# A change to a kernel

A Trainium2 kernel in raw Bass. Each change is traced through the code before it is run; then its result is given, and at the end why.

## The inputs

From the reference program:

~~~python
kernel_name = 'mk_prb_d1_jaxref_r8_b86ce2'
_drawn_inputs = setup_inputs
def setup_inputs(seed: int=0):
    np.random.seed(seed)
    _w = jnp.asarray
    def _L0_attn_setup():
        import jax, jax.numpy as jnp
        import numpy as np
        LN_EPS = 1e-05
        DENOM_EPS = 1e-06
        NUM_HEADS = 16
        def _layer_norm(x, gamma, beta):
            mu = jnp.mean(x, axis=-1, keepdims=True)
            var = jnp.mean(jnp.square(x - mu), axis=-1, keepdims=True)
            return (x - mu) * jax.lax.rsqrt(var + LN_EPS) * gamma + beta
        key = jax.random.key(seed)
        k1, k2, k3 = jax.random.split(key, 3)
        B, L, D = (4, 512, 128)
        x = jax.random.normal(k1, (B, L, D), dtype=jnp.float32)
        gamma = jnp.ones((D,), dtype=jnp.float32)
        beta = jnp.zeros((D,), dtype=jnp.float32)
        Wqkv = jax.random.normal(k2, (D, 3 * D), dtype=jnp.float32) / np.sqrt(D)
        Wout = jax.random.normal(k3, (D, D), dtype=jnp.float32) / np.sqrt(D)
        return {'x': x, 'gamma': gamma, 'beta': beta, 'Wqkv': Wqkv, 'Wout': Wout}
    _L0_attn_in = _L0_attn_setup()
    def _L0_ffn_setup():
        import jax, jax.numpy as jnp
        import numpy as np
        B, C, D = (2, 256, 128)
        I = 256
        E, K = (8, 2)
        CF = 1.25
        key = jax.random.key(seed)
        k1, k2, k3, k4 = jax.random.split(key, 4)
        scale = 0.02
        return {'hidden_states': jax.random.normal(k1, (B, C, D), jnp.float32), 'Wg': jax.random.normal(k2, (E, D), jnp.float32) * scale, 'W1': jax.random.normal(k3, (E, D, 2 * I), jnp.float32) * scale, 'W2': jax.random.normal(k4, (E, I, D), jnp.float32) * scale}
    _L0_ffn_in = _L0_ffn_setup()
    _d = {'L0_attn_x': _L0_attn_in['x'], 'L0_attn_gamma': _L0_attn_in['gamma'], 'L0_attn_beta': _L0_attn_in['beta'], 'L0_attn_Wqkv': _L0_attn_in['Wqkv'], 'L0_attn_Wout': _L0_attn_in['Wout'], 'L0_ffn_Wg': _L0_ffn_in['Wg'], 'L0_ffn_W1': _L0_ffn_in['W1'], 'L0_ffn_W2': _L0_ffn_in['W2']}
    _x0 = _d['L0_attn_x']
    _d['L0_attn_x'] = jax.random.normal(jax.random.fold_in(jax.random.key(seed), 1), (2, 1024, 128), dtype=_x0.dtype)
    del _x0
    return _d
def setup_inputs(seed=0):
    import zlib
    import numpy as np
    out = dict(_drawn_inputs(seed))
    spreads = {'L0_attn_gamma': (1.0, 0.6), 'L0_attn_beta': (0.0, 0.492)}
    factors = {'L0_ffn_Wg': 8.0, 'L0_ffn_W1': 8.0, 'L0_ffn_W2': 8.0}
    for name, (base, spread) in spreads.items():
        noise = np.random.default_rng([zlib.crc32(name.encode()), seed]).standard_normal(out[name].shape)
        drawn = base * np.exp(spread * noise) if base else spread * noise
        out[name] = jnp.asarray(drawn.astype(out[name].dtype))
    for name, factor in factors.items():
        out[name] = (out[name] * factor).astype(out[name].dtype)
    return out
~~~

## The kernel

This version passes the check below. Parts that the changes do not touch are left out, as marked.

~~~python
from contextlib import ExitStack
import concourse.bass as bass
from concourse import mybir
F32 = mybir.dt.float32
F32R = mybir.dt.float32r
F16 = mybir.dt.float16
BF16 = mybir.dt.bfloat16
I32 = mybir.dt.int32
ALU = mybir.AluOpType
ACT = mybir.ActivationFunctionType
AX = mybir.AxisListType
P = 128
LN_EPS = 1e-5
DENOM_EPS = 1e-6
HEADS = 16
TOP_K = 2
CAPACITY_FACTOR = 1.25
GROUP = 4
DENSE = 1
# ... lines 20 to 26 stand in the diff
DROPPED = 16384.0
PARTS = ((0, 3), (3, 2))
TOKEN, RANKS, GATES, ROW = 128, 129, 131, 136
def moe_attention_block(nc, x, gamma, beta, wqkv, wout, wg_t, w1, w2, out):
    B, L, D = x.shape
    N = B * L
    E, _, F2 = w1.shape
    F = F2 // 2
    T = N // P
    G = T // GROUP
    TB = L // P
    CAP = int(N * TOP_K * CAPACITY_FACTOR / E)
    ST = CAP // P
    R = E - DENSE
    RT = R * ST
    HD = D // HEADS
    FC = F // P
# ... lines 44 to 53 stand in the diff
    pieces = [[("queries", g)] for g in range(G)]
    for u in range(U + 2):
# ... lines 56 to 58 left out
    spots = [(s, c, i) for s in range(S) for c in range(FC) for i in range(2)]
# ... lines 60 to 62 left out
    sum_tiles, sums_with = [], {}
    def note_sum(name, tiles):
        sum_tiles.append(tiles)
        sums_with[name] = len(sum_tiles)
    for i in range(EARLY):
        for j in range(GROUP):
            note_sum(("early", i), (all_token_steps[i][1] + j,))
    for s in range(S):
        for c in range(FC):
            for i in range(2):
                for kind, u in pieces_at.get((s, c, i), []):
                    if kind == "projection":
                        note_sum((kind, u), (2 * u, 2 * u + 1))
# ... lines 76 to 92 stand in the diff
        def sem(name):
            return ctx.enter_context(nc.semaphore(name))
        xs = sb("xs", [P, T, D])
        acc = xs
        xa = sb("xa", [P, T, ROW])
        xn = xa[:, :, 0:D]
        xT_hi = sb("xT_hi", [P, N], F32R)
# ... lines 100 to 104 left out
        wqkv_sb = sb("wqkv_sb", [P, QKV])
# ... lines 106 to 108 left out
        wg_sb = sb("wg_sb", [P, E])
        gamma_sb = sb("gamma_sb", [P, 1])
        beta_sb = sb("beta_sb", [P, 1])
        bias = sb("bias", [P, QKV])
        ident = sb("ident", [P, P])
        earlier = sb("earlier", [P, P], BF16)
        ones_bf = sb("ones_bf", [P, P], BF16)
        head_block = sb("head_block", [P, D])
# ... lines 117 to 123 stand in the diff
        unused = sb("unused", [P, 1])
        stats = sb("stats", [P, T, 6])
# ... lines 126 to 132 left out
        rest = sb("rest", [P, T, E])
        eq = sb("eq", [P, T, E])
        chosen = sb("chosen", [P, TOP_K, T, E])
        top = [sb(f"top{k}", [P, T]) for k in range(TOP_K)]
        gap = sb("gap", [P, T])
        gap_exp = sb("gap_exp", [P, T])
        gate_sum = sb("gate_sum", [P, T])
        gate0 = sb("gate0", [P, T])
        assigned = sb("assigned", [P, T, E], BF16)
        kept = sb("kept", [P, T])
        slot_all = sb("slot_all", [P, T, E])
        drop = sb("drop", [P, T, E])
        picked = sb("picked", [P, TOP_K, T, E])
        slot = sb("slot", [P, TOP_K, T])
        slot_i = sb("slot_i", [P, TOP_K, T], I32)
        no_slot = sb("no_slot", [P, TOP_K, T])
        gate_dense = sb("gate_dense", [P, T])
# ... lines 150 to 155 stand in the diff
        y_early = sb("y_early", [P, EARLY, GROUP * P])
        gelu = [sb(f"gelu{i}", [P, GROUP * P]) for i in range(2)]
        hid = [sb(f"hid{i}", [P, FC, GROUP * P]) for i in range(2)]
        pre = sb("pre", [P, T, 2 * D])
        wqkv_g, beta_cols = (pre[:, 0:2, :].rearrange("p t n -> p (t n)")[:, a:b] for a, b in ((0, QKV), (QKV, QKV + P)))
        xT = pre[:, T // 2:T, :].rearrange("p t n -> p (t n)")
        val = sb("val", [P, T, D + 2])
        expo = sb("expo", [P, T, 2 * D])
        qT = sb("qT", [P, N])
        state = [sb(f"state{b}", [P, KVW]) for b in range(B)]
        den = sb("den", [P, 2, HEADS])
        den_inv = sb("den_inv", [P, 2, HEADS])
        att = [sb(f"att{i}", [P, 2, D]) for i in range(2)]
# ... lines 169 to 178 stand in the diff
        w2_in = [sem(f"w2_in{i}") for i in range(2)]
        vacant_stored = sem("vacant_stored")
# ... lines 181 to 188 stand in the diff
        zeros_ready = sem("zeros_ready")
        const_ready = sem("const_ready")
        pool_step = sem("pool_step")
        dve_step = sem("dve_step")
# ... lines 193 to 197 left out
        xn_act_ready = sem("xn_act_ready")
# ... lines 199 to 202 left out
        xT_ready = sem("xT_ready")
        wsmall_ready = sem("wsmall_ready")
        logits_ready = sem("logits_ready")
# ... lines 206 to 209 left out
        gap_ready = sem("gap_ready")
        gap_exp_ready = sem("gap_exp_ready")
# ... lines 212 to 217 stand in the diff
        var2_ready = sem("var2_ready")
        std2_ready = sem("std2_ready")
# ... lines 220 to 237 left out
        early_y = sem("early_y")
        xg_raw = sem("xg_raw")
# ... lines 240 to 245 stand in the diff
        down_done = sem("down_done")
        y_evac = sem("y_evac")
        acc_added = sem("acc_added")
        block = ctx.enter_context(nc.Block())
        @block.sync
        def _(sp):
            for g in range(G):
                sp.dma_start(xs[:, g * GROUP:(g + 1) * GROUP, :],
                             x_tiles[:, g * GROUP:(g + 1) * GROUP, :]).then_inc(x_in[g], 16)
            def load_w1(i):
                sp.dma_start(w1_raw[:, 2 * i:2 * i + 2, :],
                             w1[2 * i:2 * i + 2].rearrange("e p n -> p e n")).then_inc(w1_in[i], 16)
# ... lines 258 to 284 stand in the diff
        @block.gpsimd
        def _(pool):
            count = [0]
            def link(ins):
                count[0] += 1
                ins.then_inc(pool_step, 1)
                pool.wait_ge(pool_step, count[0])
            link(nc.gpsimd.memset(ident[:], 0.0))
# ... lines 293 to 303 stand in the diff
                                    base=0, pattern=[[1, P]], channel_multiplier=-1)
            nc.gpsimd.memset(ones_bf[:], 1.0)
            nc.gpsimd.iota(rank[:], pattern=[[0, T], [-1, E]], base=E, channel_multiplier=0,
                           allow_small_or_imprecise_dtypes=True)
            nc.gpsimd.iota(no_slot[:], pattern=[[N, TOP_K], [P, T]], base=R * CAP, channel_multiplier=1,
                           allow_small_or_imprecise_dtypes=True)
            link(nc.gpsimd.memset(first_slot[:], DROPPED))
            nc.gpsimd.iota(first_slot[:, :, DENSE:E], pattern=[[0, T], [CAP, R]], base=0,
                           channel_multiplier=0, allow_small_or_imprecise_dtypes=True).then_inc(const_ready, 1)
            link(nc.gpsimd.memset(head_cols[:], 1.0))
            link(nc.gpsimd.affine_select(out=head_cols[:], in_=head_cols[:], compare_op=ALU.is_ge, fill=0.0,
                                         base=0, pattern=[[-HD, HEADS]], channel_multiplier=1))
            link(nc.gpsimd.affine_select(out=head_cols[:], in_=head_cols[:], compare_op=ALU.is_ge, fill=0.0,
                                         base=HD - 1, pattern=[[HD, HEADS]], channel_multiplier=-1))
            nc.gpsimd.tensor_copy(head_block[:, :].rearrange("p (h c) -> p h c", h=HEADS),
                                  head_cols[:, :].unsqueeze(2).broadcast_to((P, HEADS, HD))).then_inc(const_ready, 1)
            pool.wait_ge(w1_hi_ready, 1)
            nc.gpsimd.tensor_tensor(w1_lo[:, 0, :], w1_raw[:, 0, :], w1_hi[:, 0, :].bitcast(F32),
                                    ALU.subtract).then_inc(w1_first_ready, 1)
            pool.wait_ge(xT_hi_ready, 1)
# ... lines 324 to 348 stand in the diff
            act.dma_start(wg_sb[:, :], wg_t).then_inc(small_in, 16)
            act.dma_start(gamma_sb[:, :], gamma).then_inc(small_in, 16)
            act.dma_start(beta_sb[:, :], beta).then_inc(small_in, 16)
            act.dma_start(wout_sb[:, :], wout).then_inc(small_in, 16)
            def root(g):
                act.wait_ge(mv_ready, g + 1)
                nc.scalar.activation(std1[:, g * GROUP:(g + 1) * GROUP], mv[:, g * GROUP:(g + 1) * GROUP, 1],
                                     ACT.Sqrt, bias=eps[:, 0:1]).then_inc(std1_ready, 1)
            def normalise(g):
                act.wait_ge(nmi_ready, g + 1)
                for t in range(g * GROUP + 2, (g + 1) * GROUP):
                    ins = nc.scalar.activation(xn[:, t, :], xs[:, t, :], ACT.Identity, scale=inv1[:, t:t + 1],
                                               bias=nmi[:, t:t + 1])
                ins.then_inc(xn_act_ready, 1)
            def transposed(g):
                act.wait_ge(xT_raw, g + 1)
                nc.scalar.activation(xT[:, g * 512:(g + 1) * 512], bank_x[g % 2][:, :],
                                     ACT.Copy).then_inc(xT_ready, 1)
            def upper_transposed(g):
                act.wait_ge(xT_ready, g + 1)
                nc.scalar.activation(xT_hi[:, g * 512:(g + 1) * 512], xT[:, g * 512:(g + 1) * 512],
                                     ACT.Copy).then_inc(xT_hi_ready, 1)
            def upper_w1(e):
                act.wait_ge(w1_in[e // 2], 16)
                nc.scalar.activation(w1_hi[:, e, :], w1_raw[:, e, :], ACT.Copy).then_inc(w1_hi_ready, 1)
# ... lines 374 to 381 left out
            root(3)
            normalise(2)
# ... lines 384 to 402 stand in the diff
                    if i >= 1:
                        act.wait_ge(early_hid, FC * (i - 1) + c + 1)
                    nc.scalar.activation(gelu[c][:, :], bank_h[2 * c][:, :], ACT.Gelu).then_inc(early_gelu, 1)
            nc.scalar.activation(unused[:, :], eps[:, :], ACT.Exp)
            act.wait_ge(inv2_ready, 1)
            def scaled_values(t):
                nc.scalar.activation(val[:, t, 0:D], bank_h[t % 4][:, 2 * D:QKV], ACT.Copy,
                                     scale=inv2[:, t:t + 1]).then_inc(val_ready, 1)
            def early_evacuate(i):
                act.wait_ge(early_down, i + 1)
                nc.scalar.activation(y_early[:, i, :], bank_x[i][:, :], ACT.Copy).then_inc(early_y, 1)
            early_evacuate(0)
            for u in range(U):
                act.wait_ge(pre_ready, 2 * u + 2)
                nc.scalar.activation(expo[:, 2 * u:2 * u + 2, :], pre[:, 2 * u:2 * u + 2, :], ACT.Exp,
                                     bias=minus_one[:, 0:1]).then_inc(exp_ready, 1)
# ... lines 419 to 477 left out
        def _(dve):
            count = [0]
            def link(ins):
                count[0] += 1
                ins.then_inc(dve_step, 1)
                dve.wait_ge(dve_step, count[0])
# ... lines 484 to 494 left out
            def normalise(g):
# ... lines 496 to 503 left out
                ins.then_inc(xn_ready, 1)
# ... lines 505 to 510 left out
            nc.vector.tensor_copy(beta_cols, beta_sb[:, 0:1].broadcast_to((P, P))).then_inc(wsmall_ready, 1)
# ... lines 512 to 514 left out
            link(nc.vector.tensor_tensor(var2[:, :], mv[:, :, 1], inv1[:, :], ALU.mult))
            nc.vector.tensor_tensor(var2[:, :], var2[:, :], inv1[:, :], ALU.mult).then_inc(var2_ready, 1)
            def first_sum(g):
                dve.wait_ge(xn_ready, g + 1)
# ... lines 519 to 568 stand in the diff
                                        xT_hi[:, g * 512:(g + 1) * 512].bitcast(F32),
                                        ALU.subtract).then_inc(xT_late_ready, 1)
            def lower_w1(e):
                dve.wait_ge(w1_hi_ready, e + 1)
                nc.vector.tensor_tensor(w1_lo[:, e, :], w1_raw[:, e, :], w1_hi[:, e, :].bitcast(F32),
                                        ALU.subtract).then_inc(w1_lo_ready, 1)
            def early_hidden(i):
                for c in range(FC):
# ... lines 577 to 584 stand in the diff
            link(nc.vector.tensor_tensor(gate_part[:, :], chosen[:, 1, :, 0], xa[:, :, GATES + 1], ALU.mult))
            link(nc.vector.tensor_tensor(gate_dense[:, :], gate_dense[:, :], gate_part[:, :], ALU.add))
            link(nc.vector.tensor_tensor(gate_dense[:, :], gate_dense[:, :], kept[:, :], ALU.mult))
            early_hidden(1)
            def queries_keys(t):
                dve.wait_ge(qkv_raw, t + 1)
                nc.vector.scalar_tensor_tensor(pre[:, t, :], bank_h[t % 4][:, 0:2 * D], inv2[:, t:t + 1],
                                               bias[:, 0:2 * D], ALU.mult, ALU.add).then_inc(pre_ready, 1)
# ... lines 593 to 596 left out
            dve.wait_ge(bias_ready, 1)
# ... lines 598 to 604 left out
            def before_sum(tiles):
                if sums[0] == 0:
                    dve.wait_ge(acc_ready, G)
# ... lines 608 to 618 stand in the diff
                    dve.wait_ge(att_raw, u + 1)
                    both = bank_a[:, 0:2 * KVW].rearrange("p (t c) -> p t c", t=2)
                    link(nc.vector.tensor_scalar(den[:, :, :], both[:, :, D:KVW], DENOM_EPS, None, ALU.add))
                    link(nc.vector.reciprocal(den_inv[:, :, :], den[:, :, :]))
                    if u >= 2:
                        dve.wait_ge(attT_raw, u - 1)
                    nc.vector.tensor_tensor(
                        att[u % 2][:, :, :].rearrange("p t (h c) -> p t h c", h=HEADS),
                        both[:, :, 0:D].rearrange("p t (h c) -> p t h c", h=HEADS),
                        den_inv[:, :, :].unsqueeze(3).broadcast_to((P, 2, HEADS, HD)), ALU.mult).then_inc(att_ready, 1)
                elif kind == "projection":
                    dve.wait_ge(proj_raw, u + 1)
                    before_sum((2 * u, 2 * u + 1))
                    nc.vector.tensor_tensor(acc[:, 2 * u:2 * u + 2, :], acc[:, 2 * u:2 * u + 2, :],
                                            bank_x[0][:, 0:2 * D].rearrange("p (t d) -> p t d", t=2),
                                            ALU.add).then_inc(acc_added, 1)
            def add_early(i):
                _, t0, nt, _ = all_token_steps[i]
                dve.wait_ge(early_y, i + 1)
                for j in range(nt):
                    before_sum((t0 + j,))
                    nc.vector.scalar_tensor_tensor(
                        acc[:, t0 + j, :], y_early[:, i, j * D:(j + 1) * D], gate_dense[:, t0 + j:t0 + j + 1],
                        acc[:, t0 + j, :], ALU.mult, ALU.add).then_inc(acc_added, 1)
            def states():
                dve.wait_ge(const_ready, 2)
                dve.wait_ge(kv_added, B)
                for b in range(B):
# ... lines 647 to 650 left out
                    nc.vector.tensor_scalar(state[b][:, D:KVW], head_cols[:, :], kv[:, D:D + 1], None,
                                            ALU.mult).then_inc(state_ready, 1)
            def split_rows(s):
                r = steps[s][3]
                cols = steps[s][2] * P
                dve.wait_ge(xg_hi_ready, r + 1)
# ... lines 657 to 662 stand in the diff
                link(nc.vector.scalar_tensor_tensor(
                    gate_pair[:, first:first + ST, :], rows[:, first:first + ST, RANKS:RANKS + TOP_K], float(E - e),
                    rows[:, first:first + ST, GATES:GATES + TOP_K], ALU.is_equal, ALU.mult))
                nc.vector.tensor_reduce(gate_slot[:, first:first + ST], gate_pair[:, first:first + ST, :],
                                        AX.X, ALU.add).then_inc(gate_ready, 1)
            def add_dense(s):
                _, t0, nt, r = steps[s]
                if r is not None:
                    return
                dve.wait_ge(down_done, s + 1)
                for j in range(nt):
                    before_sum((t0 + j,))
                    nc.vector.scalar_tensor_tensor(
                        acc[:, t0 + j, :], bank_y[:, j * D:(j + 1) * D], gate_dense[:, t0 + j:t0 + j + 1],
                        acc[:, t0 + j, :], ALU.mult, ALU.add).then_inc(acc_added, 1)
# ... lines 678 to 680 left out
            for s in range(S):
                cols = steps[s][2] * P
                for c in range(FC):
# ... lines 684 to 689 left out
                    nc.vector.tensor_tensor(hid[s % 2][:, c, 0:cols], gelu[i % 2][:, 0:cols],
                                            bank_h[2 * c + 1][:, 0:cols], ALU.mult).then_inc(hid_ready, 1)
# ... lines 692 to 695 left out
                    if c == 0 and s + 1 < S and steps[s + 1][3] is not None:
# ... lines 697 to 707 stand in the diff
                (a_hi, a_lo), (b_hi, b_lo) = halves
# ... lines 709 to 713 left out
            def transpose_group(g):
                pe.wait_ge(xn_ready, g + 1)
                pe.wait_ge(xn_act_ready, g + 1)
                if g >= 2:
                    pe.wait_ge(xT_ready, g - 1)
                for j in range(GROUP):
                    ins = nc.tensor.transpose(bank_x[g % 2][:, j * P:(j + 1) * P], xn[:, g * GROUP + j, :],
                                              ident[:, :])
# ... lines 722 to 741 stand in the diff
            def wait_halves(g):
                if g == 0:
                    pe.wait_ge(xT_first_ready, 1)
                else:
                    pe.wait_ge(xT_late_ready, g)
            def qkv_tile(t):
                wait_halves(t // GROUP)
                if t >= 4:
                    pe.wait_ge(val_ready, t - 3)
                product(bank_h[t % 4][:, 0:QKV], (x_halves(t), (wqkv_hi[:, :], wqkv_lo[:, :]))).then_inc(qkv_raw, 1)
            def early_products(i):
                e, t0, _, _ = all_token_steps[i]
                pe.wait_ge(w1_first_ready, 1)
                wait_halves(t0 // GROUP)
                right = xT_hi[:, t0 * P:(t0 + GROUP) * P], xT_lo[:, t0 * P:(t0 + GROUP) * P]
                for c in range(FC):
# ... lines 758 to 763 stand in the diff
                    ins.then_inc(early_up, 1)
            def early_results(i):
                e = all_token_steps[i][0]
                pe.wait_ge(early_hid, FC * (i + 1))
                pe.wait_ge(w2_in[min(e // 2, 1)], 16)
                for j in range(GROUP):
                    for c in range(FC):
                        ins = nc.tensor.matmul(bank_x[i][:, j * D:(j + 1) * D], hid[i][:, c, j * P:(j + 1) * P],
# ... lines 772 to 786 stand in the diff
            pe.wait_ge(wsmall_ready, 2)
            pe.wait_ge(early_gelu, FC * EARLY)
            pe.wait_ge(early_hid, FC * EARLY)
# ... lines 790 to 796 stand in the diff
                                       start=(t % TB == 0), stop=(t % TB == TB - 1))
                if t % TB == TB - 1:
                    ins.then_inc(kv_added, 1)
            for t in range(T):
                if t == RESULTS_AT:
                    early_results(1)
                qkv_tile(t)
                if t >= KV_LAG:
                    kv_tile(t - KV_LAG)
            for t in range(T - KV_LAG, T):
                kv_tile(t)
            bank_x0_read = [(early_y, EARLY)]
            def attention_piece(kind, u):
                if kind == "queries":
                    if u >= 1:
                        pe.wait_ge(qT_ready, u)
                    else:
                        pe.wait_ge(early_y, EARLY)
                    for j in range(GROUP):
                        ins = nc.tensor.transpose(bank_x[1][:, j * P:(j + 1) * P], pre[:, u * GROUP + j, 0:D],
                                                  ident[:, :])
                    ins.then_inc(qT_raw, 1)
# ... lines 819 to 927 left out
~~~

## The check

Each version is built for the chip and then run in the instruction-level simulator with its race detector on. The run must end, and the outputs must be finite and agree with the reference within bounds. A version can fail by a data race, a semaphore race, a deadlock, NaN or inf, wrong values, a read of memory that it has not written, or a refusal by the build. The simulator fills memory that was never written with NaN and refuses most reads of bytes that still belong to an earlier tile.

## Change 1, to the kernel above

~~~diff
--- before.py
+++ after.py
@@ -20,7 +20,9 @@
 EARLY = 2
 KV_LAG = 4
 RESULTS_AT = 2
-PIECE_SPOTS = 6
+PIECE_SPOTS = 8
+HALVES = 2
+FRONT = 1
 W1_IN_QKV = {1: 1, 3: 2, 5: 3}
 W1_IN_STEP = {(0, 0): 4, (0, 1): 5, (1, 0): 6, (1, 1): 7}
 LOW_IN_STEP = {(0, 0): 1, (0, 1): 2, (1, 0): 3, (1, 1): 4, (3, 1): 5, (5, 1): 6, (7, 1): 7}
@@ -44,10 +46,13 @@
     QKV = 3 * D
     KVW = D + HEADS
     assert D == P and CAP % P == 0 and sum(n for _, n in PARTS) == ST and N <= 2048 and FC == 2
-    assert TOKEN == D and DENSE == 1 and R % 2 == 1
+    TH = T // HALVES
+    GH = G // HALVES
+    assert TOKEN == D and DENSE == 1
     routed_steps = [(e, j0, nj) for e in range(DENSE, E) for j0, nj in PARTS]
     all_token_steps = [(e, g * GROUP, GROUP, None) for e in range(DENSE) for g in range(G)]
-    steps = all_token_steps[EARLY:] + [(e, j0, nj, r) for r, (e, j0, nj) in enumerate(routed_steps)]
+    steps = all_token_steps[EARLY:EARLY + FRONT] + [(e, j0, nj, r) for r, (e, j0, nj) in enumerate(routed_steps)] \
+        + all_token_steps[EARLY + FRONT:]
     S = len(steps)
     step_of_routed = [s for s in range(S) if steps[s][3] is not None]
     U = T // 2
@@ -76,17 +81,24 @@
         if s >= 1 and steps[s - 1][3] is None:
             for j in range(GROUP):
                 note_sum(("step", s - 1), (steps[s - 1][1] + j,))
-    for side in (1, 0):
+    if steps[-1][3] is None:
+        for j in range(GROUP):
+            note_sum(("step", S - 1), (steps[-1][1] + j,))
+    for k in range(TOP_K):
         for g in range(G):
-            note_sum(("routed", side, g), tuple(range(g * GROUP, (g + 1) * GROUP)))
+            note_sum(("choice", k, g), tuple(range(g * GROUP, (g + 1) * GROUP)))
+    for g in range(G):
+        note_sum(("last", g), tuple(range(g * GROUP, (g + 1) * GROUP)))
     def earlier_sum(index, tiles):
         return max([i + 1 for i in range(index) if set(sum_tiles[i]) & set(tiles)], default=0)
     x_tiles = x.rearrange("b (t p) d -> p (b t) d", p=P)
     out_tiles = out.rearrange("b (t p) d -> p (b t) d", p=P)
     x_slots = nc.dram_tensor("x_slots", [R * CAP + TOP_K * N, ROW], F32).ap()
     x_slots_tiles = x_slots[0:R * CAP, :].rearrange("(r j p) w -> p r j w", p=P, j=ST)
-    y_sums = [nc.dram_tensor(f"y_sums{i}", [N + CAP, D], F32).ap() for i in range(2)]
-    y_sums_tiles = [y.rearrange("(t p) d -> p t d", p=P) for y in y_sums]
+    y_rows = nc.dram_tensor("y_rows", [TOP_K * N + 2 * CAP, D], F32).ap()
+    y_last = nc.dram_tensor("y_last", [TOP_K * N + 2 * CAP, D], F32).ap()
+    y_rows_tiles = y_rows[0:TOP_K * N, :].rearrange("(t p) d -> p t d", p=P)
+    y_last_tiles = y_last[0:N, :].rearrange("(t p) d -> p t d", p=P)
     with ExitStack() as ctx:
         def sb(name, shape, dt=F32):
             return ctx.enter_context(nc.sbuf_tensor(name, shape, dt))
@@ -117,7 +129,7 @@
         head_cols = sb("head_cols", [P, HEADS])
         first_slot = sb("first_slot", [P, T, E])
         rank = sb("rank", [P, T, E])
-        vacant = sb("vacant", [P, ST, ROW])
+        vacant = sb("vacant", [P, 2, ST, ROW])
         zeros = sb("zeros", [P, D])
         eps = sb("eps", [P, 1])
         minus_one = sb("minus_one", [P, 1])
@@ -150,6 +162,8 @@
         gate_part = sb("gate_part", [P, T])
         gate_pair = sb("gate_pair", [P, RT, TOP_K])
         gate_slot = sb("gate_slot", [P, RT])
+        choice_row = sb("choice_row", [P, RT])
+        target_i = sb("target_i", [P, RT], I32)
         rows = sb("rows", [P, RT, ROW])
         xg_hi = [sb(f"xg_hi{i}", [P, 3 * P], F32R) for i in range(2)]
         xg_lo = [sb(f"xg_lo{i}", [P, 3 * P], F32R) for i in range(2)]
@@ -169,10 +183,13 @@
         v_bias = [att[b][:, 0, :] for b in range(B)]
         attT = [sb(f"attT{i}", [P, 2 * P]) for i in range(2)]
         fetched = expo[:, :, :].rearrange("p (k h) c -> p k (h c)", k=2).rearrange("p k (t d) -> p k t d", d=D)
+        fetched_last = qT[:, :].rearrange("p (t d) -> p t d", d=D)
         bank_x = [ctx.enter_context(nc.psum_tensor(f"bank_x{i}", [P, 512], F32)) for i in range(2)]
         bank_h = [ctx.enter_context(nc.psum_tensor(f"bank_h{i}", [P, 512], F32)) for i in range(4)]
         bank_y = ctx.enter_context(nc.psum_tensor("bank_y", [P, 512], F32))
         bank_a = ctx.enter_context(nc.psum_tensor("bank_a", [P, 512], F32))
+        logit_bank = [bank[:, 384:384 + TH * E].rearrange("p (t e) -> p t e", e=E) for bank in (bank_y, bank_a)]
+        before_bank = [bank[:, 0:TH * E].rearrange("p (t e) -> p t e", e=E) for bank in (bank_h[3], bank_y)]
         x_in = [sem(f"x_in{g}") for g in range(G)]
         small_in = sem("small_in")
         w1_in = [sem(f"w1_in{i}") for i in range(E // 2)]
@@ -181,8 +198,10 @@
         zeros_stored = sem("zeros_stored")
         rows_out = sem("rows_out")
         rows_in = [sem(f"rows_in{e}") for e in range(R)]
-        y_added = [sem(f"y_added{i}") for i in range(2)]
-        fetched_in = [[sem(f"fetched_in{i}_{g}") for g in range(G)] for i in range(2)]
+        y_stored = sem("y_stored")
+        y_last_stored = sem("y_last_stored")
+        fetched_in = [[sem(f"fetched_in{k}_{g}") for g in range(G)] for k in range(TOP_K)]
+        last_in = [sem(f"last_in{g}") for g in range(G)]
         out_stored = sem("out_stored")
         ident_ready = sem("ident_ready")
         vacant_ready = sem("vacant_ready")
@@ -212,6 +231,7 @@
         assigned_ready = sem("assigned_ready")
         before_ready = sem("before_ready")
         slots_ready = sem("slots_ready")
+        kept_ready = sem("kept_ready")
         inv2_ready = sem("inv2_ready")
         bias_raw = sem("bias_raw")
         bias_ready = sem("bias_ready")
@@ -240,6 +260,7 @@
         xg_hi_ready = sem("xg_hi_ready")
         xg_lo_ready = sem("xg_lo_ready")
         gate_ready = sem("gate_ready")
+        target_ready = sem("target_ready")
         up_done = sem("up_done")
         gelu_ready = sem("gelu_ready")
         hid_ready = sem("hid_ready")
@@ -258,27 +279,34 @@
             load_w1(0)
             sp.dma_start(w2_sb[:, 0:2, :, :],
                          w2[0:2].rearrange("e (c p) d -> p e c d", p=P)).then_inc(w2_in[0], 16)
-            sp.wait_ge(vacant_ready, 1)
+            sp.wait_ge(vacant_ready, 2)
             for r in range(R):
-                sp.dma_start(x_slots_tiles[:, r, :, :], vacant[:, :, :]).then_inc(vacant_stored, 16)
+                sp.dma_start(x_slots_tiles[:, r, :, :], vacant[:, r % 2, :, :]).then_inc(vacant_stored, 16)
             for i in range(1, E // 2):
                 load_w1(i)
             sp.dma_start(w2_sb[:, 2:E, :, :],
                          w2[2:E].rearrange("e (c p) d -> p e c d", p=P)).then_inc(w2_in[1], 16)
             sp.wait_ge(zeros_ready, 1)
-            for i in range(2):
-                sp.dma_start(y_sums_tiles[i][:, :, :],
-                             zeros[:, :].unsqueeze(1).broadcast_to((P, T + ST, D))).then_inc(zeros_stored, 16)
+            for k in range(TOP_K):
+                sp.dma_start(y_rows_tiles[:, k * T:(k + 1) * T, :],
+                             zeros[:, :].unsqueeze(1).broadcast_to((P, T, D))).then_inc(zeros_stored, 16)
+            sp.dma_start(y_last_tiles[:, :, :],
+                         zeros[:, :].unsqueeze(1).broadcast_to((P, T, D))).then_inc(zeros_stored, 16)
             sp.wait_ge(rows_out, 16 * TOP_K * T)
             for r in range(R):
                 sp.dma_start(rows[:, r * ST:(r + 1) * ST, :], x_slots_tiles[:, r, :, :]).then_inc(rows_in[r], 16)
-            for i in (1, 0):
-                sp.wait_ge(y_added[i], 16 * ST * len(range(i, R, 2)))
+            sp.wait_ge(y_stored, 16 * ST * (R - 1))
+            for k in range(TOP_K):
                 for g in range(G):
-                    sp.dma_start(fetched[:, i, g * GROUP:(g + 1) * GROUP, :],
-                                 y_sums_tiles[i][:, g * GROUP:(g + 1) * GROUP, :]).then_inc(fetched_in[i][g], 16)
+                    sp.dma_start(fetched[:, k, g * GROUP:(g + 1) * GROUP, :],
+                                 y_rows_tiles[:, k * T + g * GROUP:k * T + (g + 1) * GROUP, :]
+                                 ).then_inc(fetched_in[k][g], 16)
+            sp.wait_ge(y_last_stored, 16 * ST)
             for g in range(G):
-                sp.wait_ge(acc_added, sums_with["routed", 0, g])
+                sp.dma_start(fetched_last[:, g * GROUP:(g + 1) * GROUP, :],
+                             y_last_tiles[:, g * GROUP:(g + 1) * GROUP, :]).then_inc(last_in[g], 16)
+            for g in range(G):
+                sp.wait_ge(acc_added, sums_with["last", g])
                 sp.dma_start(out_tiles[:, g * GROUP:(g + 1) * GROUP, :],
                              acc[:, g * GROUP:(g + 1) * GROUP, :]).then_inc(out_stored, 16)
             sp.wait_ge(out_stored, 16 * G)
@@ -293,11 +321,12 @@
             nc.gpsimd.affine_select(out=ident[:], in_=ident[:], compare_op=ALU.not_equal, fill=1.0,
                                     base=0, pattern=[[-1, P]], channel_multiplier=1).then_inc(ident_ready, 1)
             link(nc.gpsimd.memset(vacant[:], 0.0))
-            nc.gpsimd.iota(vacant[:, :, TOKEN:TOKEN + 1].bitcast(I32), pattern=[[P, ST], [0, 1]], base=N,
-                           channel_multiplier=1).then_inc(vacant_ready, 1)
+            for i in range(2):
+                nc.gpsimd.iota(vacant[:, i, :, TOKEN:TOKEN + 1], pattern=[[P, ST], [0, 1]], base=TOP_K * N + i * CAP,
+                               channel_multiplier=1, allow_small_or_imprecise_dtypes=True).then_inc(vacant_ready, 1)
             link(nc.gpsimd.memset(xa[:, :, D:ROW], 0.0))
-            nc.gpsimd.iota(xa[:, :, TOKEN:TOKEN + 1].bitcast(I32), pattern=[[P, T], [0, 1]], base=0,
-                           channel_multiplier=1)
+            nc.gpsimd.iota(xa[:, :, TOKEN:TOKEN + 1], pattern=[[P, T], [0, 1]], base=0,
+                           channel_multiplier=1, allow_small_or_imprecise_dtypes=True)
             nc.gpsimd.memset(zeros[:], 0.0).then_inc(zeros_ready, 1)
             link(nc.gpsimd.memset(earlier[:], 1.0))
             nc.gpsimd.affine_select(out=earlier[:], in_=earlier[:], compare_op=ALU.is_gt, fill=0.0,
@@ -324,25 +353,26 @@
             nc.gpsimd.tensor_tensor(xT_lo[:, 0:512], xT[:, 0:512], xT_hi[:, 0:512].bitcast(F32),
                                     ALU.subtract).then_inc(xT_first_ready, 1)
             pool.wait_ge(vacant_stored, 16 * R)
-            pool.wait_ge(xn_act_ready, G)
-            for k in range(TOP_K):
-                pool.wait_ge(slots_ready, k + 1)
-                for t in range(T):
-                    nc.gpsimd.indirect_dma_start(
-                        x_slots, bass.IndirectOffsetOnAxis(ap=slot_i[:, k, t:t + 1], axis=0), xa[:, t, :], None,
-                    ).then_inc(rows_out, 16)
-            pool.wait_ge(zeros_stored, 16 * 2)
+            for h in range(HALVES):
+                pool.wait_ge(xn_act_ready, (h + 1) * GH)
+                for k in range(TOP_K):
+                    pool.wait_ge(slots_ready, TOP_K * h + k + 1)
+                    for t in range(h * TH, (h + 1) * TH):
+                        nc.gpsimd.indirect_dma_start(
+                            x_slots, bass.IndirectOffsetOnAxis(ap=slot_i[:, k, t:t + 1], axis=0), xa[:, t, :], None,
+                        ).then_inc(rows_out, 16)
+            pool.wait_ge(zeros_stored, 16 * (TOP_K + 1))
             for r in range(R):
-                if r >= 2:
-                    pool.wait_ge(y_added[r % 2], 16 * ST * (r // 2))
+                if 2 <= r < R - 1:
+                    pool.wait_ge(y_stored, 16 * ST * (r - 1))
+                pool.wait_ge(target_ready, r + 1)
                 for i, (j0, nj) in enumerate(PARTS):
                     pool.wait_ge(y_evac, len(PARTS) * r + i + 1)
                     for n in range(r * ST + j0, r * ST + j0 + nj):
                         nc.gpsimd.indirect_dma_start(
-                            y_sums[r % 2],
-                            bass.IndirectOffsetOnAxis(ap=rows[:, n, TOKEN:TOKEN + 1].bitcast(I32), axis=0),
-                            rows[:, n, 0:D], None, compute_op=ALU.add,
-                        ).then_inc(y_added[r % 2], 16)
+                            y_rows if r < R - 1 else y_last,
+                            bass.IndirectOffsetOnAxis(ap=target_i[:, n:n + 1], axis=0), rows[:, n, 0:D], None,
+                        ).then_inc(y_stored if r < R - 1 else y_last_stored, 16)
         @block.scalar
         def _(act):
             act.dma_start(wqkv_sb[:, :], wqkv).then_inc(small_in, 16)
@@ -384,19 +414,23 @@
             transposed(1)
             normalise(3)
             transposed(2)
-            upper_w1(0)
             act.wait_ge(var2_ready, 1)
             nc.scalar.activation(std2[:, :], var2[:, :], ACT.Sqrt, bias=eps[:, 0:1]).then_inc(std2_ready, 1)
+            nc.scalar.activation(unused[:, :], eps[:, :], ACT.Exp)
+            transposed(3)
+            upper_w1(0)
             upper_transposed(0)
-            transposed(3)
-            nc.scalar.activation(unused[:, :], eps[:, :], ACT.Exp)
+            def gap_power(h):
+                act.wait_ge(gap_ready, h + 1)
+                nc.scalar.activation(gap_exp[:, h * TH:(h + 1) * TH], gap[:, h * TH:(h + 1) * TH],
+                                     ACT.Exp).then_inc(gap_exp_ready, 1)
+            gap_power(0)
             for g in range(1, G):
                 upper_transposed(g)
+            gap_power(1)
             act.wait_ge(bias_raw, 1)
             nc.scalar.activation(bias[:, 0:2 * D], bank_a[:, 0:2 * D], ACT.Copy, bias=1.0)
             nc.scalar.activation(bias[:, 2 * D:QKV], bank_a[:, 2 * D:QKV], ACT.Copy).then_inc(bias_ready, 1)
-            act.wait_ge(gap_ready, 1)
-            nc.scalar.activation(gap_exp[:, :], gap[:, :], ACT.Exp).then_inc(gap_exp_ready, 1)
             for i in range(EARLY):
                 for c in range(FC):
                     act.wait_ge(early_up, FC * i + c + 1)
@@ -519,50 +553,68 @@
                 dve.wait_ge(xn_act_ready, g + 1)
                 nc.vector.tensor_tensor(acc[:, g * GROUP:(g + 1) * GROUP, :], xs[:, g * GROUP:(g + 1) * GROUP, :],
                                         xn[:, g * GROUP:(g + 1) * GROUP, :], ALU.add).then_inc(acc_ready, 1)
-            for g in range(G - 1):
-                first_sum(g)
+            first_sum(0)
+            first_sum(1)
+            def of_half(ap, h):
+                return ap[:, h * TH:(h + 1) * TH]
+            def over_experts(ap):
+                return ap.unsqueeze(2).broadcast_to((P, TH, E))
+            def choose(h):
+                scores = logits = logit_bank[h]
+                for k in range(TOP_K):
+                    first = of_half(xa, h)[:, :, RANKS + k]
+                    link(nc.vector.tensor_reduce(of_half(top[k], h), scores, AX.X, ALU.max))
+                    if k == 1:
+                        nc.vector.tensor_tensor(of_half(gap, h), of_half(top[1], h), of_half(top[0], h),
+                                                ALU.subtract).then_inc(gap_ready, 1)
+                    link(nc.vector.tensor_tensor(of_half(eq, h), scores, over_experts(of_half(top[k], h)), ALU.is_equal))
+                    link(nc.vector.tensor_tensor(of_half(eq, h), of_half(eq, h), of_half(rank, h), ALU.mult))
+                    link(nc.vector.tensor_reduce(first, of_half(eq, h), AX.X, ALU.max))
+                    link(nc.vector.tensor_tensor(of_half(chosen[:, k, :, :], h), of_half(eq, h), over_experts(first),
+                                                 ALU.is_equal))
+                    if k == 0:
+                        link(nc.vector.scalar_tensor_tensor(of_half(rest, h), of_half(chosen[:, 0, :, :], h), -3e38, logits,
+                                                            ALU.mult, ALU.add))
+                        scores = of_half(rest, h)
+                nc.vector.tensor_tensor(of_half(assigned, h), of_half(chosen[:, 0, :, :], h),
+                                        of_half(chosen[:, 1, :, :], h), ALU.add).then_inc(assigned_ready, 1)
+            def gates(h):
+                dve.wait_ge(gap_exp_ready, h + 1)
+                link(nc.vector.tensor_scalar(of_half(gate_sum, h), of_half(gap_exp, h), 1.0, None, ALU.add))
+                link(nc.vector.reciprocal(of_half(gate0, h), of_half(gate_sum, h)))
+                nc.vector.tensor_copy(of_half(xa, h)[:, :, GATES], of_half(gate0, h))
+                nc.vector.tensor_tensor(of_half(xa, h)[:, :, GATES + 1], of_half(gate0, h), of_half(gap_exp, h), ALU.mult)
+            def slots(h):
+                dve.wait_ge(before_ready, h + 1)
+                before = before_bank[h]
+                nc.vector.tensor_scalar(of_half(drop, h), before, float(CAP), DROPPED, ALU.is_ge, ALU.mult)
+                link(nc.vector.tensor_tensor(of_half(slot_all, h), before, of_half(first_slot, h), ALU.add))
+                link(nc.vector.tensor_tensor(of_half(slot_all, h), of_half(slot_all, h), of_half(drop, h), ALU.add))
+                for k in range(TOP_K):
+                    taken = of_half(picked[:, k, :, :], h)
+                    link(nc.vector.tensor_tensor(taken, of_half(chosen[:, k, :, :], h), of_half(slot_all, h), ALU.mult))
+                    link(nc.vector.tensor_reduce(of_half(slot[:, k, :], h), taken, AX.X, ALU.add))
+                    nc.vector.tensor_tensor(of_half(slot_i[:, k, :], h), of_half(slot[:, k, :], h),
+                                            of_half(no_slot[:, k, :], h), ALU.min).then_inc(slots_ready, 1)
+                nc.vector.tensor_scalar(of_half(kept, h), before[:, :, 0], float(CAP), None,
+                                        ALU.is_lt).then_inc(kept_ready, 1)
+            dve.wait_ge(const_ready, 1)
+            dve.wait_ge(logits_ready, 1)
+            choose(0)
+            gates(0)
+            slots(0)
+            first_sum(2)
             dve.wait_ge(std2_ready, 1)
             nc.vector.reciprocal(inv2[:, :], std2[:, :]).then_inc(inv2_ready, 1)
+            dve.wait_ge(logits_ready, 2)
+            choose(1)
+            gates(1)
+            first_sum(3)
+            slots(1)
             link(nc.vector.tensor_scalar(wqkv_g, wqkv_sb[:, :], gamma_sb[:, 0:1], None, ALU.mult))
             link(nc.vector.tensor_copy(wqkv_hi[:, :], wqkv_g))
             nc.vector.tensor_tensor(wqkv_lo[:, :], wqkv_g, wqkv_hi[:, :].bitcast(F32),
                                     ALU.subtract).then_inc(wsmall_ready, 1)
-            first_sum(G - 1)
-            def over_experts(ap):
-                return ap.unsqueeze(2).broadcast_to((P, T, E))
-            dve.wait_ge(const_ready, 1)
-            dve.wait_ge(logits_ready, 1)
-            scores = logits = bank_y[:, 0:T * E].rearrange("p (t e) -> p t e", e=E)
-            for k in range(TOP_K):
-                first = xa[:, :, RANKS + k]
-                link(nc.vector.tensor_reduce(top[k][:, :], scores, AX.X, ALU.max))
-                if k == 1:
-                    nc.vector.tensor_tensor(gap[:, :], top[1][:, :], top[0][:, :], ALU.subtract).then_inc(gap_ready, 1)
-                link(nc.vector.tensor_tensor(eq[:, :, :], scores, over_experts(top[k][:, :]), ALU.is_equal))
-                link(nc.vector.tensor_tensor(eq[:, :, :], eq[:, :, :], rank[:, :, :], ALU.mult))
-                link(nc.vector.tensor_reduce(first, eq[:, :, :], AX.X, ALU.max))
-                link(nc.vector.tensor_tensor(chosen[:, k, :, :], eq[:, :, :], over_experts(first), ALU.is_equal))
-                if k == 0:
-                    link(nc.vector.scalar_tensor_tensor(rest[:, :, :], chosen[:, 0, :, :], -3e38, logits,
-                                                        ALU.mult, ALU.add))
-                    scores = rest[:, :, :]
-            nc.vector.tensor_tensor(assigned[:, :, :], chosen[:, 0, :, :], chosen[:, 1, :, :],
-                                    ALU.add).then_inc(assigned_ready, 1)
-            dve.wait_ge(gap_exp_ready, 1)
-            link(nc.vector.tensor_scalar(gate_sum[:, :], gap_exp[:, :], 1.0, None, ALU.add))
-            link(nc.vector.reciprocal(gate0[:, :], gate_sum[:, :]))
-            nc.vector.tensor_copy(xa[:, :, GATES], gate0[:, :])
-            nc.vector.tensor_tensor(xa[:, :, GATES + 1], gate0[:, :], gap_exp[:, :], ALU.mult)
-            dve.wait_ge(before_ready, 1)
-            before = bank_y[:, 128:128 + T * E].rearrange("p (t e) -> p t e", e=E)
-            nc.vector.tensor_scalar(drop[:, :, :], before, float(CAP), DROPPED, ALU.is_ge, ALU.mult)
-            link(nc.vector.tensor_tensor(slot_all[:, :, :], before, first_slot[:, :, :], ALU.add))
-            link(nc.vector.tensor_tensor(slot_all[:, :, :], slot_all[:, :, :], drop[:, :, :], ALU.add))
-            for k in range(TOP_K):
-                link(nc.vector.tensor_tensor(picked[:, k, :, :], chosen[:, k, :, :], slot_all[:, :, :], ALU.mult))
-                link(nc.vector.tensor_reduce(slot[:, k, :], picked[:, k, :, :], AX.X, ALU.add))
-                nc.vector.tensor_tensor(slot_i[:, k, :], slot[:, k, :], no_slot[:, k, :], ALU.min).then_inc(slots_ready, 1)
-            nc.vector.tensor_scalar(kept[:, :], before[:, :, 0], float(CAP), None, ALU.is_lt).then_inc(slots_ready, 1)
             def lower_transposed(g):
                 dve.wait_ge(xT_hi_ready, g + 1)
                 nc.vector.tensor_tensor(xT_lo[:, g * 512:(g + 1) * 512], xT[:, g * 512:(g + 1) * 512],
@@ -577,8 +629,8 @@
                     dve.wait_ge(early_gelu, FC * i + c + 1)
                     nc.vector.tensor_tensor(hid[i % 2][:, c, :], gelu[c][:, :], bank_h[2 * c + 1][:, :],
                                             ALU.mult).then_inc(early_hid, 1)
+            early_hidden(0)
             lower_transposed(1)
-            early_hidden(0)
             lower_transposed(2)
             lower_transposed(3)
             link(nc.vector.tensor_tensor(gate_dense[:, :], chosen[:, 0, :, 0], xa[:, :, GATES], ALU.mult))
@@ -608,11 +660,11 @@
                 elif earlier_sum(sums[0], tiles):
                     dve.wait_ge(acc_added, earlier_sum(sums[0], tiles))
                 sums[0] += 1
-            def add_fetched(side, g):
+            def add_rows(name, g, arrived, came):
                 group = slice(g * GROUP, (g + 1) * GROUP)
-                dve.wait_ge(fetched_in[side][g], 16)
+                dve.wait_ge(arrived, 16)
                 before_sum(tuple(range(g * GROUP, (g + 1) * GROUP)))
-                nc.vector.tensor_tensor(acc[:, group, :], acc[:, group, :], fetched[:, side, group, :],
+                nc.vector.tensor_tensor(acc[:, group, :], acc[:, group, :], came[:, group, :],
                                         ALU.add).then_inc(acc_added, 1)
             def attention_piece(kind, u):
                 if kind == "numerators":
@@ -657,6 +709,15 @@
                 nc.vector.tensor_tensor(xg_lo[r % 2][:, 0:cols], bank_x[0][:, 0:cols],
                                         xg_hi[r % 2][:, 0:cols].bitcast(F32),
                                         ALU.subtract).then_inc(xg_lo_ready, 1)
+            def slot_targets(e):
+                tiles = slice((e - DENSE) * ST, (e - DENSE + 1) * ST)
+                if e < E - 1:
+                    link(nc.vector.tensor_scalar(choice_row[:, tiles], rows[:, tiles, RANKS + 1], float(E - e), float(N),
+                                                 ALU.is_equal, ALU.mult))
+                    ins = nc.vector.tensor_tensor(target_i[:, tiles], choice_row[:, tiles], rows[:, tiles, TOKEN], ALU.add)
+                else:
+                    ins = nc.vector.tensor_copy(target_i[:, tiles], rows[:, tiles, TOKEN])
+                ins.then_inc(target_ready, 1)
             def slot_gates(e):
                 first = (e - DENSE) * ST
                 dve.wait_ge(rows_in[e - DENSE], 16)
@@ -697,11 +758,15 @@
                         split_rows(s + 1)
                         if steps[s + 1][1] == 0:
                             slot_gates(steps[s + 1][0])
+                            slot_targets(steps[s + 1][0])
                 if s >= 1:
                     add_dense(s - 1)
-            for side in (1, 0):
+            add_dense(S - 1)
+            for k in range(TOP_K):
                 for g in range(G):
-                    add_fetched(side, g)
+                    add_rows(("choice", k, g), g, fetched_in[k][g], fetched[:, k, :, :])
+            for g in range(G):
+                add_rows(("last", g), g, last_in[g], fetched_last)
         @block.tensor
         def _(pe):
             def product(dst, halves):
@@ -722,20 +787,34 @@
                 ins.then_inc(xT_raw, 1)
             def logits_group(g):
                 pe.wait_ge(xT_ready, g + 1)
+                h = g // GH
                 for t in range(g * GROUP, (g + 1) * GROUP):
-                    ins = nc.tensor.matmul(bank_y[:, t * E:(t + 1) * E], xT[:, t * P:(t + 1) * P], wg_sb[:, :],
+                    ins = nc.tensor.matmul(logit_bank[h][:, t - h * TH, :], xT[:, t * P:(t + 1) * P], wg_sb[:, :],
                                            start=True, stop=True)
-                if g == G - 1:
+                if g % GH == GH - 1:
                     ins.then_inc(logits_ready, 1)
+            def earlier_choices(h):
+                pe.wait_ge(assigned_ready, h + 1)
+                before = before_bank[h]
+                t0 = h * TH
+                nc.tensor.matmul(before, earlier[:, :], assigned[:, t0:t0 + TH, :], start=True, stop=False)
+                for t in range(t0 + TH - 1):
+                    first = max(t + 1, t0)
+                    ins = nc.tensor.matmul(before[:, first - t0:, :], ones_bf[:, :],
+                                           assigned[:, t:t + 1, :].broadcast_to((P, t0 + TH - first, E)),
+                                           start=False, stop=(t == t0 + TH - 2))
+                ins.then_inc(before_ready, 1)
             pe.wait_ge(ident_ready, 1)
             transpose_group(0)
             transpose_group(1)
             pe.wait_ge(wsmall_ready, 1)
             logits_group(0)
+            logits_group(1)
             transpose_group(2)
-            logits_group(1)
             transpose_group(3)
+            pe.wait_ge(const_ready, 1)
             logits_group(2)
+            earlier_choices(0)
             logits_group(3)
             nc.tensor.matmul(bank_a[:, 0:QKV], beta_cols, wqkv_sb[:, :],
                              start=True, stop=True).then_inc(bias_raw, 1)
@@ -758,6 +837,9 @@
                     if i >= 1:
                         pe.wait_ge(early_gelu, FC * (i - 1) + c + 1)
                         pe.wait_ge(early_hid, FC * (i - 1) + c + 1)
+                    if (i, c) == (0, 1):
+                        earlier_choices(1)
+                        pe.wait_ge(kept_ready, 1)
                     for h, first in enumerate((c * P, F + c * P)):
                         left = w1_hi[:, e, first:first + P], w1_lo[:, e, first:first + P]
                         ins = product(bank_h[2 * c + h][:, :], (left, right))
@@ -772,15 +854,6 @@
                                                w2_sb[:, e, c, :], start=(c == 0), stop=(c == FC - 1))
                 ins.then_inc(early_down, 1)
             early_products(0)
-            pe.wait_ge(const_ready, 1)
-            pe.wait_ge(assigned_ready, 1)
-            before = bank_y[:, 128:128 + T * E]
-            nc.tensor.matmul(before, earlier[:, :], assigned[:, :, :], start=True, stop=False)
-            for t in range(T - 1):
-                ins = nc.tensor.matmul(before[:, (t + 1) * E:].rearrange("p (t e) -> p t e", e=E), ones_bf[:, :],
-                                       assigned[:, t:t + 1, :].broadcast_to((P, T - 1 - t, E)),
-                                       start=False, stop=(t == T - 2))
-            ins.then_inc(before_ready, 1)
             early_products(1)
             pe.wait_ge(xT_ready, G)
             early_results(0)
@@ -790,7 +863,7 @@
             def kv_tile(t):
                 b = t // TB
                 if t == 0:
-                    pe.wait_ge(slots_ready, TOP_K + 1)
+                    pe.wait_ge(kept_ready, HALVES)
                 pe.wait_ge(qk_ready, t // 2 + 1)
                 pe.wait_ge(val_ready, t + 1)
                 ins = nc.tensor.matmul(bank_y[:, b * (D + 2):(b + 1) * (D + 2)], pre[:, t, D:2 * D], val[:, t, :],
~~~

### Trace

1. The hunks in order.
- Constants: `PIECE_SPOTS = 8`, `HALVES`, `FRONT`.
- `steps`: all-token tile group g2, then 14 routed steps, then g3 last. The `R % 2` assert is removed.
- Sum list: an extra ("step", S-1), then ("choice", k, g) and ("last", g).
- DRAM: `y_sums` is replaced by `y_rows` and `y_last`, both [5376, 128].
- SBUF: `vacant` doubled, `choice_row` and `target_i` added, `fetched_last` laid over `qT`.
- PSUM: `logit_bank` = columns 384:448 of `bank_y` and `bank_a`; `before_bank` = columns 0:64 of `bank_h[3]` and `bank_y`.
- Semaphores: `y_stored`, `y_last_stored`, `last_in`, `kept_ready`, `target_ready`. `y_added` is removed.
- SP: two vacant patterns, three zero stores, new fetches.
- Pool: scatter by halves; plain scatter of results in place of accumulate.
- ACT: reordered, with `gap_power(h)`.
- DVE: `choose`, `gates`, `slots` per half; `slot_targets`; new final sums.
- PE: `logits_group` per half; `earlier_choices(h)`.

2. Sizes. N=2048, T=16, E=8, R=7, CAP=640, ST=5, TH=8, GH=2, S=16. `TH * E` = 64, so 384:448 fits a 512-column bank. `vacant` grows by 2720 bytes a partition and the rest is small; the total cannot be formed from the printed lines.

3. `earlier_choices` by hand. For h=0, the triangular product covers tiles 0..7; t=0 gives first=1, and t=6 gives first=7 with stop. For h=1, t0=8 and t runs 0..14: t=0..7 have first=8 (the whole half), t=8 has first=9, t=14 has first=15 with `before[:, 7:, :]` and stop. Tile 8 therefore counts tiles 0..7. The prefix is right. `assigned` of both halves is covered by `pe.wait_ge(assigned_ready, h + 1)`, and `earlier` and `ones_bf` by the `const_ready` wait moved ahead.

4. Can the half pipeline deadlock? DVE `slots(0)` needs `before_ready` 1. PE gives it after `logits_group(2)`, which needs `xT_ready` 3. ACT `transposed(2)` and `transposed(3)` both stand before `gap_power(0)`. `gates(0)` needs `gap_exp_ready` 1, behind `upper_w1(0)`, a load that depends on no engine. `choose(1)` needs `logits_ready` 2, from `logits_group(3)`, right after `earlier_choices(0)`. `slots(1)` needs `before_ready` 2, produced inside `early_products(0)` at (0,1), before PE waits for `wsmall_ready` 2. `early_hidden(0)` now precedes `lower_transposed(1)`; its gelu needs only `early_products(0)`, whose low halves come from the Pool. No cycle shows.

5. Bank reuse. `bank_h[3]` holds before-counts of half 0 until `slots(0)` increments `kept_ready`; PE waits `kept_ready` 1 before the c=1 products that write banks 2 and 3. `bank_y` columns 0:64 are overwritten by `kv_tile` only after `pe.wait_ge(kept_ready, HALVES)`. Both are closed by those waits.

6. `bank_a`: are the half-1 logits safe beside the bias? ACT reads columns 0:384 after `gap_power(1)`, which waits `gap_ready` 2; by then DVE has made its last read of `logits` (the linked k=0 op), so the two readers are ordered. The PE bias product follows `logits_group(3)` at once, and DVE never waits on `bias_raw`. The bytes are disjoint (0:384 against 384:448), but it is one bank, which the Trainium skill's PSUM page says must be guarded by bank × quadrant. In time, DVE first has `slots(0)`, `first_sum(2)` and a reciprocal to do, so actual overlap looks unlikely. A possible B, not certain.

7. Scatter by halves. `slots_ready` goes 1, 2 in half 0 and 3, 4 in half 1; Pool waits 2h+k+1, which matches. `xa` ranks and gates of a half are written by DVE ahead of its `slots_ready` increments, and half-1 writes touch other tiles. SP waits `rows_out` at its full 16·32. This holds.

8. Targets. A real row with second choice e has rank E-e, so it goes to N+token; otherwise to token. Each (token, choice) pair names one row. Vacant rows hold 4096 + (r%2)·640 + 0..639, with ranks 0, so no offset is added; the maximum 5375 is within 5376 rows. All values are exact in fp32. Expert 7 stores to `y_last` by token alone, and `y_last` rows 0:2048 are zeroed first. The values are right if the stores are ordered. `slot_targets` follows `slot_gates`, which waits `rows_in`; Pool waits `target_ready` r+1.

9. Are stores to the same vacant rows ordered? Experts r and r-2 share them. The guard is `pool.wait_ge(y_stored, 16 * ST * (r - 1))`. At r=2 it asks for 80. By then Pool has issued 5 stores for r=0 and 5 for r=1, all incrementing `y_stored` by 16, so up to 160 can arrive. No wait stands between the issue of r=0's stores and r=1's: `if 2 <= r` skips r=1, and `y_evac` and `target_ready` say nothing of DMA completion.

10. Can r=1's increments help meet that 80? The skill's DMA page states that the 16 engines finish independently, that completion is not ordered between DMAs, and that two DMAs in flight sharing a semaphore let a later one fill the count for an earlier one. Four stores of r=0 (64) plus one of r=1 (16) satisfy 80 while r=0's fifth store is in flight. Middle trip r=4: the wait is 240, issued 320, same shape. r=5: 320 of 400.

The removed code used `y_added[r % 2]` with `16 * ST * (r // 2)`: at r=2, only r=0 had incremented that semaphore, so the wait was for everything outstanding. The new single semaphore loses that. The consequence in memory is an unordered write pair on vacant rows between r and r-2, whose contents nobody fetches; the wait itself is the fault.

11. Other partial waits. `zeros_stored` 48 of 48, `vacant_stored` 112 of 112, the final `y_stored` 480 of 480, `y_last_stored` 80 of 80, and one semaphore per `last_in[g]` are all full counts. Only step 9's wait is partial. Last readers of `qT` before the `fetched_last` load lie in left-out PE lines; no finding rests on them.

12. Weighing. Values, counts and waits of the routing halves hold. The wait on `y_stored` with the next expert's stores in flight can be met by different increments on every run from r=2 to r=5; the shared `bank_a` of step 6 is a weaker possibility. The forecast is a semaphore race. A pass would need the checker to treat DMAs of one Pool queue as completing in order.

Verdict before the run: it fails with a semaphore race (chance of passing: 35 in 100).

### Result

The version failed with a data race.

~~~text
PsumBankConflict: PSUM bank conflict (core 0): DVE READ(bank_a) and the earlier PE WRITE(bank_a) both use PSUM bank 7, partitions 0-31, and nothing orders them: the earlier instruction is PE instruction #41 and engine DVE is only synchronized with PE instructions through #40.
Prior Instruction I-1365 :  PE Matmult out=[dt.float32@bank_a_set:[[512, 128], [1, 384]]] in=[dt.float32@wqkv_sb_set:[[384, 128], [1, 384]], dt.float32@pre_set+384:[[4096, 128], [1, 128]]] start_tensor_calc=True stop_tensor_calc=True tile_size=(128, 128) tile_position=(0, 0)  update:S[bias_raw]++1
Current Instruction I-858 : DVE TensorReduce wait:S[logits_ready]>=2 out=[dt.float32@top0_set+8:[[16, 128], [1, 8]]] in=[dt.float32@bank_a_set+384:[[512, 128], [8, 8], [1, 8]]] op=AluOpType.max axis=AxisListType.X  update:S[dve_step]++1
~~~

## Trying a fix

Step 6 holds: `choose(1)`'s `TensorReduce` knows PE only through #40, by `logits_ready` 2, while #41, the bias product, writes `bank_a`. DVE must also wait for `bias_raw` 1. Steps 9 and 10 leave `y_stored` 80 ambiguous; asking for every store issued, 160 at r=2, closes that.

~~~diff
--- before.py
+++ after.py
@@ -365,5 +365,5 @@
             for r in range(R):
                 if 2 <= r < R - 1:
-                    pool.wait_ge(y_stored, 16 * ST * (r - 1))
+                    pool.wait_ge(y_stored, 16 * ST * r)
                 pool.wait_ge(target_ready, r + 1)
                 for i, (j0, nj) in enumerate(PARTS):
@@ -608,4 +608,5 @@
             nc.vector.reciprocal(inv2[:, :], std2[:, :]).then_inc(inv2_ready, 1)
             dve.wait_ge(logits_ready, 2)
+            dve.wait_ge(bias_raw, 1)
             choose(1)
             gates(1)
~~~

PE issues the bias product straight after `logits_group(3)`, so the new DVE wait adds no cycle, and ACT still reads `bank_a` only after `gap_ready` 2. The Pool waits become 160, 240, 320 and 400, each equal to what was issued; SP's 480 stays full. The remaining risk is reuse of `expo` or `qT` by the fetches, whose last readers are partly left out. A pass is more likely than not. Chance of passing: 70 in 100.

The patched version passed the check.

The run confirms that the two waits together pass; it tested neither alone, so it does not show that the `y_stored` hunk was needed, and the patched version was not run on a chip. The patch cures the bank conflict. It gives up the overlap of `choose(1)` with the bias product, and the Pool wait now also holds each store from r=2 to r=5 behind those of r-1, more order than the vacant rows need.

## Why change 1 failed

The rule is the skill's PSUM page: two engines may not be in one bank and quadrant at once, so disjoint columns need an order as well. An increment on one matmul says nothing of the matmul issued after it. Before the change the logits lay in `bank_y` and the bias product in `bank_a`, which ACT read after `bias_raw`; separate banks protected these lines.

On a chip an overlap would raise `PSUM_COLLISION`, and by that page colliding reads mostly return wrong data. Nothing forbids the overlap, but DVE has `slots(0)`, `first_sum(2)` and a reciprocal to finish first, so it is unlikely in time (not run).

The trace in hindsight. Step 6 reached the exact pair, recalled the bank rule and noted that DVE never waits on `bias_raw`, then set it aside because "actual overlap looks unlikely". Timing was assumed to count. The race detector asks for an ordering edge, and the code shows none, so a data race was certain.

Step 12 therefore ranked wrongly. Its claim that the waits of the routing halves hold was false too, since the half-1 logits lack an order against the bias product. `choose(1)` also runs long before the first result store, so even with step 9 right, the bank conflict is met first. Its closing sentence, that a pass needed only ordered Pool DMAs, ignored step 6.

The counts in steps 9 and 10 recount correctly (80 of 160, 240 of 320, 320 of 400), and the removed `y_added[r % 2]` with `16 * ST * (r // 2)` did wait for all that was issued on that semaphore. By rule the fault is real: the increments of r=1 are ordered neither after the wait nor after those of r=0 that it counts. The patched version waits for all that was issued; whether the checker would have flagged the old count is not run.

To carry over. When a change moves data into a PSUM bank that another product also writes, look for waits that order every pair of accesses by two engines to the same quadrant of that bank, even at disjoint columns. A likely time gap is not an order.
